# A change to a kernel

A Trainium2 kernel in Tile for eight cores. Each change is traced through the code before it is run; then its result is given, and at the end why.

## The inputs

From the reference program:

~~~python
kernel_name = 'mk_sandwich_d1_jaxref_r4_b7be8c'
~~~

The reference program's inputs, by name, type and shape, before any split over the cores:

~~~text
L0_attn_x: bfloat16 [2, 4096, 256]
L0_attn_W_in: bfloat16 [1024, 256]
L0_attn_W_x: bfloat16 [34, 512]
L0_attn_W_dt: bfloat16 [512, 1]
L0_attn_b_dt: bfloat16 [512]
L0_attn_A_log: bfloat16 [512, 16]
L0_attn_B_bias: bfloat16 [16]
L0_attn_C_bias: bfloat16 [16]
L0_attn_B_norm_w: bfloat16 [16]
L0_attn_C_norm_w: bfloat16 [16]
L0_attn_rope_freqs: bfloat16 [8]
L0_attn_D: bfloat16 [512]
L0_attn_W_out: bfloat16 [256, 512]
L0_ffn_ln1_g: bfloat16 [256]
L0_ffn_ln1_b: bfloat16 [256]
L0_ffn_w1: bfloat16 [1024, 256]
L0_ffn_b1: bfloat16 [1024]
L0_ffn_ln2_g: bfloat16 [1024]
L0_ffn_ln2_b: bfloat16 [1024]
L0_ffn_w2: bfloat16 [256, 1024]
L0_ffn_b2: bfloat16 [256]
~~~

## The kernel

This version passes the check below. Parts that the changes do not touch are left out, as marked.

~~~python
import contextlib
import numpy as np
import concourse.bass as bass
from concourse import mybir
A = mybir.AluOpType
F = mybir.ActivationFunctionType
bf = mybir.dt.bfloat16
f32 = mybir.dt.float32
i32 = mybir.dt.int32
X = mybir.AxisListType.X
ENG = mybir.EngineType
NT = 9
NC = 1088
NP = 1090
SBS = [(0, 6), (6, 9)]
HALO = [48, 24, 24, 24] + [12] * 12
DECAY = 16.7
PIECES = [(64, 576), (576, 1088), (0, 64)]
def col(t):
    return 0 if t == 0 else 64 + 128 * (t - 1)
def input_shard_spec():
    return {}
def kernel(tc, ins, outs):
    nc = tc.nc
    V, S, G, T = nc.vector, nc.scalar, nc.gpsimd, nc.tensor
# ... lines 26 to 36 left out
    P = es.enter_context(tc.sbuf_pool(name="P", bufs=1))
    DR = es.enter_context(tc.tile_pool(name="DR", bufs=1, space=bass.MemoryType.DRAM))
    QF = es.enter_context(tc.sbuf_pool(name="QF", bufs=1))
    fs = contextlib.ExitStack()
    FP = fs.enter_context(tc.sbuf_pool(name="FP", bufs=1))
    F2 = fs.enter_context(tc.sbuf_pool(name="F2", bufs=3))
    PF = fs.enter_context(tc.psum_pool(name="PF", bufs=7))
    PW = fs.enter_context(tc.psum_pool(name="PW", bufs=1))
    def mm():
        return PF.tile([128, 512], f32, name="mm", tag="mm")
    def mmb():
        return PF.tile([128, 1024], bf, name="mmb", tag="mm")
    xt = P.tile([128, NT, 256], bf, name="xt")
# ... lines 50 to 54 left out
    fl = P.tile([128, 10], f32, name="fl")
    nc.sync.dma_start(out=fl[:], in_=ftab[bass.ds(pid, 1), :, :].rearrange("o p f -> (o p) f"))
    def vec(name, n, pool=P, eng=nc.sync):
        t = pool.tile([128, n], bf, name="v_" + name)
        eng.dma_start(out=t[:], in_=ins[name][:].rearrange("(c p) -> p c", p=128))
        return t
    def bc(name, o, eng=nc.sync):
        a = ins[name][:]
        eng.dma_start(out=o, in_=a.unsqueeze(0).to_broadcast([128, a.shape[0]]))
    Alog = FP.tile([128, 4, 16], bf, name="Alog")
    nc.scalar.dma_start(out=Alog[:], in_=ins["L0_attn_A_log"][:, :].rearrange("(c p) s -> p c s", p=128))
    WinT = FP.tile([128, 2, 1024], bf, name="WinT")
    nc.scalar.dma_start_transpose(WinT[:], ins["L0_attn_W_in"][:, :])
    w1T = FP.tile([128, 2, 1024], bf, name="w1T")
    w2T = FP.tile([128, 8, 256], bf, name="w2T")
    WoT = P.tile([128, 4, 256], bf, name="WoT")
# ... lines 71 to 73 left out
    wxn = FP.tile([34, 512], bf, name="wxn")
    nc.gpsimd.dma_start(out=wxn[:], in_=ins["L0_attn_W_x"][:, :])
    wdt = FP.tile([128, 4], bf, name="wdt")
# ... lines 77 to 79 left out
    g1 = vec("L0_ffn_ln1_g", 2, FP)
    be1 = vec("L0_ffn_ln1_b", 2, FP)
    be2 = vec("L0_ffn_ln2_b", 8, FP)
    b1 = vec("L0_ffn_b1", 8, FP)
    bias32 = FP.tile([128, 32], bf, name="bias32")
    nw32 = FP.tile([128, 32], bf, name="nw32")
# ... lines 86 to 89 left out
    frq = FP.tile([128, 8], bf, name="frq")
    bc("L0_attn_rope_freqs", frq[:])
    Dd = vec("L0_attn_D", 4, FP)
    b2b = FP.tile([128, 256], bf, name="b2b")
    bc("L0_ffn_b2", b2b[:])
    ident = P.tile([128, 128], bf, name="ident")
    onesb = P.tile([128, 128], bf, name="onesb")
    V.memset(onesb[:], 1.0)
    G.affine_select(out=ident[:], in_=onesb[:], pattern=[[1, 128]], compare_op=A.is_equal, fill=0.0, base=0, channel_multiplier=-1)
    mhalf = P.tile([128, 32], f32, name="mhalf")
    V.memset(mhalf[:], -0.5)
    phalf = P.tile([128, 32], f32, name="phalf")
    V.memset(phalf[:], 0.5)
    onesf = P.tile([128, 128], f32, name="onesf")
    V.memset(onesf[:], 1.0)
    o512f = FP.tile([128, 128], f32, name="o512f")
    V.memset(o512f[:], 1.0 / 512)
    tri = FP.tile([128, 128], f32, name="tri")
    G.affine_select(out=tri[:], in_=onesf[:], pattern=[[1, 128]], compare_op=A.is_ge, fill=0.0, base=0, channel_multiplier=-1)
    ntop = FP.tile([128, 128], f32, name="ntop")
    V.memset(ntop[:], 0.0)
    V.memset(ntop[0:64, :], -1.0)
    o512 = FP.tile([128, 1], bf, name="o512")
    V.memset(o512[:], 1.0 / 512)
    xz = FP.tile([128, 256], bf, name="xz")
    V.memset(xz[:], 0.0)
    o1024 = P.tile([128, 128], bf, name="o1024")
    V.memset(o1024[:], 1.0 / 1024)
    xp = P.tile([128, 4, NP], bf, name="xp")
    sz = P.tile([128, 4, NP], bf, name="sz")
    dt16 = P.tile([128, 4, NP], bf, name="dt16")
    at = ax = QF.tile([128, 4, NP], bf, name="at", tag="qa")
    rr = QF.tile([128, 4, NP], bf, name="rr", tag="qb")
    rx = QF.tile([128, 4, NP], bf, name="rx", tag="qc")
    G.memset(dt16[:, :, NC:NP], 0.0)
    G.memset(rr[:, :, NC:NP], 0.0)
    mx = FP.tile([128, NT + 1], f32, name="mx")
    V.memset(mx[:, 0:1], 0.0)
    hl = P.tile([128, 64], f32, name="hl")
    V.memset(hl[:], 0.0)
    WxT = FP.tile([128, 4, 34], bf, name="WxT")
    WxB = FP.tile([128, 4, 2, 128], bf, name="WxB")
    wdtf = FP.tile([128, 4], f32, name="wdtf")
    bdtf = FP.tile([128, 4], f32, name="bdtf")
    def rpow(o, i, n, scale, eps, half, pool):
        t = pool.tile([128, 32], f32, name="rpt")
        V.tensor_scalar(t[:, 0:n], i, scale, eps, A.mult, A.add)
        G.tensor_tensor(o, t[:, 0:n], half[:, 0:n], A.pow)
    ms_ = tc.manual_schedule(engines={ENG.Activation, ENG.PE, ENG.Pool})
# ... lines 139 to 141 left out
    warm = PW.tile([128, 512], f32, name="warm", tag="mw")
    for _ in range(22):
        T.matmul(warm[:, 0:256], o1024[:], xz[:], start=True, stop=True)
    Ac = P.tile([128, 64], f32, name="Ac")
    S.activation(Ac[:], Alog[:].rearrange("p c s -> p (c s)"), F.Exp)
    epst = FP.tile([128, 1], f32, name="epst")
    V.memset(epst[:], 1e-5)
    S.preload_act_table(F.Sqrt)
    st = FP.tile([128, NT, 6], f32, name="st")
    mv = FP.tile([128, NT, 2], f32, name="mv")
    sd = FP.tile([128, NT], f32, name="sd")
    rs = FP.tile([128, NT], f32, name="rs")
    xnT = FP.tile([128, 2, NP], bf, name="xnT")
    V.memset(mv[:, 0, :], 1.0)
    def ln_stats(g_):
        for j in g_:
            q = 64 if j == 0 else 128
            V.bn_stats(st[0:q, j, :], xt[0:q, j, :])
            if j != g_[0]:
                i = g_[g_.index(j) - 1]
                q = 64 if i == 0 else 128
                V.bn_aggr(mv[0:q, i, :], st[0:q, i, :])
        q = 64 if g_[-1] == 0 else 128
        V.bn_aggr(mv[0:q, g_[-1], :], st[0:q, g_[-1], :])
    def ln_apply(js):
        p = mmb()
        o = 0
        for j in js:
            q = 64 if j == 0 else 128
            xn = F2.tile([128, 256], bf, name="xn")
            V.tensor_scalar(xn[0:q, :], xt[0:q, j, :], mv[0:q, j, 0:1], rs[0:q, j:j + 1], A.subtract, A.mult)
            for k in range(2):
                T.transpose(p[:, k * 512 + o:k * 512 + o + q], xn[0:q, k * 128:(k + 1) * 128], ident[0:q, 0:q])
            o += q
        pv = p[:].rearrange("p (k c) -> p k c", k=2)[:, :, 0:o]
        S.activation(xnT[:, :, col(js[0]):col(js[0]) + o], pv, F.Identity)
    def proj(e0, a, b):
        n = b - a
        r = []
        if n == 64:
            p = mm()
            for e in range(4):
                for k in range(2):
                    T.matmul(p[:, e * 64:(e + 1) * 64], WinT[:, k, (e0 + e) * 128:(e0 + e + 1) * 128], xnT[:, k, a:b], start=k == 0, stop=k == 1)
            return [p]
        for e in range(4):
            p = mm()
            for k in range(2):
                T.matmul(p[:, 0:n], WinT[:, k, (e0 + e) * 128:(e0 + e + 1) * 128], xnT[:, k, a:b], start=k == 0, stop=k == 1)
            r.append(p)
        return r
    def psilu(ps_, dst, a, b, es_=range(4)):
        if b - a == 64:
            S.activation(dst[:, :, a:b], ps_[0][:, 0:256].rearrange("p (e n) -> p e n", e=4), F.Silu)
            return
        for e in es_:
            S.activation(dst[:, e, a:b], ps_[e][:, 0:b - a], F.Silu)
    def heat(n):
        for _ in range(n):
            T.matmul(warm[:, 0:256], o1024[:], xz[:], start=True, stop=True)
    absw = FP.tile([128, 4], f32, name="absw")
    def abs_sum(w, o):
        for i in range(2):
            V.tensor_reduce(absw[:, o + i:o + i + 1], w[:, i * 1024:(i + 1) * 1024], axis=X, op=A.add, apply_absolute_value=True)
    ln_stats((1, 2, 3, 4))
    S.activation(sd[:, 1:5], mv[:, 1:5, 1], F.Sqrt, bias=epst[:])
    V.bn_stats(st[:, 5, :], xt[:, 5, :])
    V.reciprocal(rs[:, 1:5], sd[:, 1:5])
    ln_apply((1, 2, 3, 4))
    pt = mmb()
    for c in range(4):
        T.transpose(pt[:, c * 34:(c + 1) * 34], wxn[:, c * 128:(c + 1) * 128], ident[0:34, 0:34])
    heat(8)
    px0 = proj(0, *PIECES[0])
    ln_stats((5, 6, 7, 8, 0))
    S.activation(sd[:, 5:9], mv[:, 5:9, 1], F.Sqrt, bias=epst[:])
    S.activation(sd[:, 0:1], mv[:, 0:1, 1], F.Sqrt, bias=epst[:])
    S.preload_act_table(F.Silu)
    V.tensor_copy(wdtf[:], wdt[:])
    V.tensor_copy(bdtf[:], bdt[:])
    V.reciprocal(rs[:, 5:9], sd[:, 5:9])
    V.reciprocal(rs[:, 0:1], sd[:, 0:1])
    V.tensor_scalar(rs[0:64, 0:1], rs[0:64, 0:1], fl[0:64, 1:2], None, A.mult)
    psilu(px0, xp, *PIECES[0], es_=(0, 1))
    ln_apply((5, 6, 7, 8))
    ln_apply((0,))
    psilu(px0, xp, *PIECES[0], es_=(2, 3))
    V.tensor_copy(WxT[:].rearrange("p c s -> p (c s)"), pt[:, 0:136])
    V.tensor_copy(WxB[:], WxT[:, :, 32:34].unsqueeze(3).to_broadcast([128, 4, 2, 128]))
    V.tensor_scalar(Ac[:], Ac[:], -1.0, -1e-4, A.mult, A.min)
    px1 = proj(0, *PIECES[1])
    psilu(px1, xp, *PIECES[1])
    abs_sum(w2T[:].rearrange("p a b -> p (a b)"), 2)
    abs_sum(w1T[:].rearrange("p a b -> p (a b)"), 0)
    W1g = P.tile([128, 2, 1024], bf, name="W1g")
    W2c = P.tile([128, 8, 257], bf, name="W2c")
    b1p = P.tile([128, 8], f32, name="b1p")
    cbc = P.tile([128, 256], f32, name="cbc")
    m1s = P.tile([128, 2], f32, name="m1s")
    t1 = FP.tile([128, 2, 1024], bf, name="t1")
    t2 = P.tile([128, 8, 256], bf, name="t2")
    w2x = FP.tile([128, 8, 256], bf, name="w2x")
    thr = FP.tile([128, 4], f32, name="thr")
    diagD = P.tile([128, 4, 128], bf, name="diagD")
    def pw():
        return PW.tile([128, 512], f32, name="mw", tag="mw")
    def flat(t):
        return t[:].rearrange("p a b -> p (a b)")
    def tern(src, tmp, tn, idx, eng=V):
        eng.tensor_scalar(tmp, src, thr[:, 2 + idx:3 + idx], None, A.is_lt)
        eng.tensor_scalar(tn, src, thr[:, idx:idx + 1], None, A.is_gt)
        eng.tensor_tensor(tn, tn, tmp, A.subtract)
    be2b = FP.tile([128, 8, 128], bf, name="be2b")
    g2f = P.tile([128, 8], f32, name="g2f")
    Ddf = P.tile([128, 4], f32, name="Ddf")
    g1f = FP.tile([128, 2], f32, name="g1f")
    G.tensor_copy(be2b[:], be2[:].unsqueeze(2).to_broadcast([128, 8, 128]))
    psilu(proj(0, *PIECES[2]), xp, *PIECES[2])
    th = FP.tile([128, NC], f32, name="th")
    lam = P.tile([128, NC], bf, name="lam")
    acc = FP.tile([128, 8], f32, name="acc")
    frqf = FP.tile([128, 8], f32, name="frqf")
    pds = []
    for a, b in PIECES:
        pl = mm()
        for c in range(4):
            T.matmul(pl[:, 0:b - a], WxB[:, c, 1, :], xp[:, c, a:b], start=c == 0, stop=c == 3)
        S.activation(th[:, a:b], pl[:, 0:b - a], F.Tanh, scale=0.5)
        pd = mm()
        for c in range(4):
            T.matmul(pd[:, 0:b - a], WxB[:, c, 0, :], xp[:, c, a:b], start=c == 0, stop=c == 3)
        pds.append(pd)
    for i, (a, b) in enumerate(PIECES):
        for c in range(4):
            S.activation(dt16[:, c, a:b], pds[i][:, 0:b - a], F.Softplus, scale=wdtf[:, c:c + 1], bias=bdtf[:, c:c + 1], **({"accum_out": acc[:, i * 4 + c:i * 4 + c + 1]} if i < 2 else {}))
    S.activation(frqf[:], frq[:], F.Softplus)
    p = pw()
    T.matmul(p[:, 0:4], onesf[:], absw[:], start=True, stop=True)
    V.tensor_copy(Ddf[:], Dd[:])
    V.tensor_copy(g1f[:], g1[:])
    V.tensor_reduce(m1s[:], p[:, 0:4].rearrange("p (a b) -> p a b", b=2), axis=X, op=A.add)
    V.tensor_scalar(m1s[:], m1s[:], 1.0 / 262144, 1e-5, A.mult, A.max)
    V.tensor_scalar(thr[:, 0:2], m1s[:], 0.5, None, A.mult)
    V.tensor_scalar(thr[:, 2:4], m1s[:], -0.5, None, A.mult)
    V.tensor_scalar(g2f[:], g2[:], m1s[:, 1:2], None, A.mult)
    V.memset(W2c[:, :, 256:257], 1.0)
    tern(flat(w2T)[:, 0:1024], flat(w2x)[:, 0:1024], flat(t2)[:, 0:1024], 1, G)
    V.tensor_scalar(lam[:], th[:], 0.5, 0.5, A.mult, A.add)
    V.tensor_tensor(lam[:, 64:65], lam[:, 64:65], fl[:, 0:1], A.max)
    RT = P.tile([128, NT, 34], bf, name="RT")
    bn = FP.tile([128, NT, 32], f32, name="bn")
    sq = FP.tile([128, NT, 32], f32, name="sq")
    ms = FP.tile([128, 2 * NT], f32, name="ms")
    r2 = FP.tile([128, 2 * NT], f32, name="r2")
    ps = mm()
    for j in range(NT):
        for c in range(4):
            T.matmul(ps[:, j * 32:j * 32 + 32], xp[:, c, col(j):col(j) + 128], WxT[:, c, 0:32], start=c == 0, stop=c == 3)
    V.tensor_tensor(bn[:], ps[:, 0:NT * 32].rearrange("p (j s) -> p j s", s=32), bias32[:].unsqueeze(1).to_broadcast([128, NT, 32]), A.add)
    V.tensor_tensor(sq[:], bn[:], bn[:], A.mult)
    V.tensor_reduce(ms[:], sq[:].rearrange("p j (b s) -> p (j b) s", b=2), axis=X, op=A.add)
    rpow(r2[:], ms[:], 2 * NT, 1.0 / 16, float(np.finfo(np.float32).eps), mhalf, F2)
    V.tensor_tensor(bn[:], bn[:], nw32[:].unsqueeze(1).to_broadcast([128, NT, 32]), A.mult)
    lb = lam[:].unsqueeze(1)
    def products(a, b, la, lz, eng):
        eng.tensor_tensor(at[:, :, a:b], dt16[:, :, a:b], lb[:, :, a:b].to_broadcast([128, 4, b - a]), A.mult)
        eng.tensor_tensor(rr[:, :, a:b], dt16[:, :, a:b], at[:, :, a:b], A.subtract)
    def products2(a, b, la, lz, eng):
        eng.tensor_tensor(rx[:, :, la:lz], rr[:, :, la + 1:lz + 1], xp[:, :, la:lz], A.mult)
        eng.tensor_tensor(ax[:, :, a:b], at[:, :, a:b], xp[:, :, a:b], A.mult)
    for i in range(2):
        tern(w1T[:, i, :], W1g[:, i, :], t1[:, i, :], 0)
    for k in range(2):
        V.tensor_scalar(W1g[:, k, :], t1[:, k, :], g1f[:, k:k + 1], None, A.mult)
    tern(flat(w2T)[:, 1024:2048], flat(w2x)[:, 1024:2048], flat(t2)[:, 1024:2048], 1)
    products(64, 576, 64, 575, V)
    accr = FP.tile([128, 1], f32, name="accr")
    V.tensor_reduce(accr[:], acc[:], axis=X, op=A.add)
    ptot = mm()
    T.matmul(ptot[:, 0:1], o512f[:], accr[:], start=True, stop=True)
    tot = P.tile([128, 1], f32, name="tot")
    V.tensor_copy(tot[:], ptot[:, 0:1])
    tots = P.tile([128, 8, 1], f32, name="tots")
    with tc.collective(replica_groups=[list(range(8))], shared_outs=[tots[:]], sems=1) as cc:
        (recv,) = cc.sems
        inc = cc.remote_dma_broadcast_einops(tots[:], tot[:], remote_sem=recv, repeat="R p f -> S p R f")
        cc.wait_inc(recv, inc, acquire=[tots[:]])
    win = FP.tile([128, 3, 4], f32, name="win")
    wa = FP.tile([128, 4, 16], f32, name="wa")
    worst = FP.tile([128, 1], f32, name="worst")
    isbad = FP.tile([128, 1], f32, name="isbad")
    badi = P.tile([1, 1], i32, name="badi")
    Av = Ac[:].rearrange("p (c s) -> p c s", s=16)
    for i, (h, s0, s1) in enumerate(((48, 0, 1), (24, 1, 4), (12, 4, 16))):
        V.tensor_reduce(win[:, i, :], dt16[:, :, 64 - h:64], axis=X, op=A.add)
        V.tensor_tensor(wa[:, :, s0:s1], Av[:, :, s0:s1], win[:, i, :].unsqueeze(2).to_broadcast([128, 4, s1 - s0]), A.mult)
    V.tensor_reduce(worst[:], wa[:].rearrange("p c s -> p (c s)"), axis=X, op=A.max)
    V.tensor_scalar(isbad[:], worst[:], -DECAY, fl[:, 1:2], A.is_gt, A.mult)
    pbad = mm()
    T.matmul(pbad[0:1, 0:1], onesf[:, 0:1], isbad[:], start=True, stop=True)
    V.tensor_copy(badi[:], pbad[0:1, 0:1])
    pm = mm()
    for j in list(range(1, NT)) + [0]:
        for c in range(4):
            T.matmul(pm[:, j:j + 1], dt16[:, c, col(j):col(j) + 128], o512[:], start=c == 0, stop=c == 3)
    md = FP.tile([128, NT], f32, name="md")
    V.tensor_scalar(frqf[:], frqf[:], float(1 / (2 * np.pi)), None, A.mult)
    V.tensor_copy(md[:], pm[:, 0:NT])
    V.tensor_tensor_scan(mx[:, 1:NT], onesf[:, 0:NT - 1], md[:, 1:NT], 0.0, A.mult, A.add)
    pc = PW.tile([128, 512], f32, name="mw", tag="mw")
    T.matmul(pc[:, 0:NT], tri[:], md[:], start=True, stop=False)
    T.matmul(pc[:, 1:NT], onesf[:], mx[:, 0:NT - 1], start=False, stop=False)
    T.matmul(pc[:, 0:1], ntop[:], md[:, 0:1], start=False, stop=True)
    pz0 = proj(4, *PIECES[0])
    psilu(pz0, sz, *PIECES[0])
    pz1 = proj(4, *PIECES[1])
    psilu(pz1, sz, *PIECES[1])
    products2(64, 576, 64, 575, V)
    products(0, 64, 0, 64, V)
    products2(0, 64, 0, 64, V)
    MG = float(1.5 * 2 ** 23)
    dg = P.tile([128, NT, 17, 128], bf, name="dg")
    md_.__exit__(None, None, None)
    def exact_state():
        FB = ff.enter_context(tc.sbuf_pool(name="FB", bufs=1))
        G_ = FB.tile([128, 64], f32, name="fG")
        cum0 = FB.tile([128, 1], f32, name="fcum")
        first = FB.tile([128, 1], f32, name="ffirst")
# ... lines 370 to 373 left out
        with tc.For_i(0, (me % 4) * 16, 1) as i:
            B1 = 65
            xb = FB.tile([128, 256], bf, name="fx")
            nc.sync.dma_start(out=xb[0:B1, :], in_=x[bass.ds(nc.s_assert_within((me - me % 4) * 1024 + i * 64, 0, 7104), B1), :])
            fst = FB.tile([128, 6], f32, name="fst")
            fmv = FB.tile([128, 2], f32, name="fmv")
            fr = FB.tile([128, 1], f32, name="fr")
            V.bn_stats(fst[0:B1, :], xb[0:B1, :])
            V.bn_aggr(fmv[0:B1, :], fst[0:B1, :])
            S.activation(fr[0:B1, :], fmv[0:B1, 1:2], F.Sqrt, bias=epst[0:B1, :])
            V.reciprocal(fr[0:B1, :], fr[0:B1, :])
            fxn = FB.tile([128, 256], bf, name="fxn")
            V.tensor_scalar(fxn[0:B1, :], xb[0:B1, :], fmv[0:B1, 0:1], fr[0:B1, :], A.subtract, A.mult)
            p = mmb()
            for k in range(2):
                T.transpose(p[:, k * 128:k * 128 + B1], fxn[0:B1, k * 128:(k + 1) * 128], ident[0:B1, 0:B1])
            fxT = FB.tile([128, 2, 128], bf, name="fxT")
            V.tensor_copy(fxT[:, :, 0:B1], p[:, 0:256].rearrange("p (k c) -> p k c", k=2)[:, :, 0:B1])
            p = mm()
            for e in range(4):
                for k in range(2):
                    T.matmul(p[:, e * 128:e * 128 + B1], WinT[:, k, e * 128:(e + 1) * 128], fxT[:, k, 0:B1], start=k == 0, stop=k == 1)
            fxp = FB.tile([128, 4, 128], bf, name="fxp")
            S.activation(fxp[:, :, 0:B1], p[:].rearrange("p (e n) -> p e n", e=4)[:, :, 0:B1], F.Silu)
            p = mm()
            for h in range(2):
                for c in range(4):
                    T.matmul(p[:, h * 128:h * 128 + B1], WxB[:, c, h, :], fxp[:, c, 0:B1], start=c == 0, stop=c == 3)
            fla = FB.tile([128, 128], f32, name="fla")
            S.activation(fla[:, 0:B1], p[:, 128:128 + B1], F.Tanh, scale=0.5)
            V.tensor_scalar(fla[:, 0:B1], fla[:, 0:B1], 0.5, 0.5, A.mult, A.add)
            V.tensor_tensor(fla[:, 0:1], fla[:, 0:1], first[:], A.max)
            V.memset(first[:], 0.0)
            fdt = FB.tile([128, 4, 128], bf, name="fdt")
            for c in range(4):
                S.activation(fdt[:, c, 0:B1], p[:, 0:B1], F.Softplus, scale=wdtf[:, c:c + 1], bias=bdtf[:, c:c + 1])
            fat = FB.tile([128, 4, 128], bf, name="fat")
            frr = FB.tile([128, 4, 128], bf, name="frr")
            V.tensor_tensor(fat[:, :, 0:B1], fdt[:, :, 0:B1], fla[:, 0:B1].unsqueeze(1).to_broadcast([128, 4, B1]), A.mult)
            V.tensor_tensor(frr[:, :, 0:B1], fdt[:, :, 0:B1], fat[:, :, 0:B1], A.subtract)
            V.tensor_tensor(fat[:, :, 0:64], fat[:, :, 0:64], fxp[:, :, 0:64], A.mult)
            frx = FB.tile([128, 4, 64], bf, name="frx")
            V.tensor_tensor(frx[:], frr[:, :, 1:65], fxp[:, :, 0:64], A.mult)
            p = mm()
            for c in range(4):
                T.matmul(p[0:64, c * 128:(c + 1) * 128], fat[:, c, 0:64], ident[:], start=True, stop=False)
                T.matmul(p[0:64, c * 128:(c + 1) * 128], frx[:, c, :], ident[:], start=False, stop=True)
            fwT = FB.tile([64, 512], bf, name="fwT")
            S.activation(fwT[:], p[0:64, :], F.Identity)
            p = mm()
            for c in range(4):
                T.matmul(p[0:64, 0:16], fxp[:, c, 0:64], WxT[:, c, 0:16], start=c == 0, stop=c == 3)
            for c in range(4):
                T.matmul(p[0:64, 16:17], fdt[:, c, 0:64], o512[:], start=c == 0, stop=c == 3)
            fmd = FB.tile([64, 1], f32, name="fmd")
            V.tensor_copy(fmd[:], p[0:64, 16:17])
            fb = FB.tile([64, 16], f32, name="fb")
            V.tensor_tensor(fb[:], p[0:64, 0:16], bias32[0:64, 0:16], A.add)
            p = mm()
            T.matmul(p[0:64, 0:1], tri[0:64, 0:64], fmd[:], start=True, stop=True)
            T.matmul(p[:, 1:2], onesf[0:64, :], fmd[:], start=True, stop=True)
            fcu = FB.tile([64, 1], f32, name="fcu")
            V.tensor_tensor(fcu[:], p[0:64, 0:1], cum0[0:64, :], A.add)
            V.tensor_tensor(cum0[:], cum0[:], p[:, 1:2], A.add)
            fsq = FB.tile([64, 16], f32, name="fsq")
            fms = FB.tile([64, 1], f32, name="fms")
# ... lines 440 to 444 left out
            fan = FB.tile([64, 2, 8], f32, name="fan")
            fkk = FB.tile([64, 2, 8], f32, name="fkk")
            fsc = FB.tile([64, 2, 8], f32, name="fsc")
            V.tensor_scalar(fan[:, 0], frqf[0:64, :], fcu[:], None, A.mult)
            V.tensor_scalar(fan[:, 1], fan[:, 0], 0.25, None, A.add)
            V.tensor_scalar(fkk[:], fan[:], MG, MG, A.add, A.subtract)
            V.tensor_tensor(fan[:], fan[:], fkk[:], A.subtract)
            S.activation(fsc[:], fan[:], F.Sin, scale=float(2 * np.pi * (1 - 2e-7)))
            fq = [FB.tile([64, 8], f32, name=f"fq{t}") for t in range(4)]
            f2 = fb[:].rearrange("p (s t) -> p s t", t=2)
# ... lines 455 to 458 left out
            fR = FB.tile([64, 16], bf, name="fR")
            fo = fR[:].rearrange("p (s t) -> p s t", t=2)
            V.tensor_tensor(fo[:, :, 0], fq[0][:], fq[1][:], A.subtract)
            V.tensor_tensor(fo[:, :, 1], fq[2][:], fq[3][:], A.add)
            fdg = FB.tile([64, 16, 64], bf, name="fdg")
            G.affine_select(out=fdg[:], in_=fR[:].unsqueeze(2).to_broadcast([64, 16, 64]), pattern=[[0, 16], [1, 64]], compare_op=A.is_equal, fill=0.0, base=0, channel_multiplier=-1)
            for c in range(4):
                fg = FB.tile([128, 16, 64], bf, name="fg")
                for h in range(2):
                    p = mm()
                    for s in range(8):
                        k = c * 16 + h * 8 + s
                        T.matmul(p[:, s * 64:(s + 1) * 64], fwT[:, c * 128:(c + 1) * 128], fdg[:, h * 8 + s, :], start=True, stop=True)
                        fE = FB.tile([128, 64], f32, name="fE")
                        S.activation(fE[:], fdt[:, c, 0:64], F.Exp, scale=Ac[:, k:k + 1])
                        V.tensor_tensor_scan(fg[:, h * 8 + s, :], fE[:], p[:, s * 64:(s + 1) * 64], G_[:, k:k + 1], A.mult, A.add)
                V.tensor_copy(G_[:, c * 16:(c + 1) * 16], fg[:, :, 63])
# ... lines 476 to 484 left out
    pmk = FP.tile([128, 8], f32, name="pmk")
    V.tensor_tensor(pmk[:], fl[:, 2:10], tots[:].rearrange("p r o -> p (r o)"), A.mult)
    off = FP.tile([128, 1], f32, name="off")
    V.tensor_reduce(off[:], pmk[:], axis=X, op=A.add)
    ang = FP.tile([128, 2, NT, 8], f32, name="ang")
    kk = FP.tile([128, 2, NT, 8], f32, name="kk")
    V.scalar_tensor_tensor(ang[:, 0], pc[:, 0:NT].unsqueeze(2).to_broadcast([128, NT, 8]), off[:], frqf[:].unsqueeze(1).to_broadcast([128, NT, 8]), A.add, A.mult)
    V.tensor_scalar(ang[:, 1], ang[:, 0], 0.25, None, A.add)
    V.tensor_scalar(kk[:], ang[:], MG, MG, A.add, A.subtract)
    V.tensor_tensor(ang[:], ang[:], kk[:], A.subtract)
    wT = P.tile([128, NT, 512], bf, name="wT")
    rT = P.tile([128, NT, 512], bf, name="rT")
    def wt(j, p):
        q = 64 if j == 0 else 128
        js = slice(col(j), col(j) + q)
        for c in range(4):
            T.matmul(p[0:q, c * 128:(c + 1) * 128], ax[:, c, js], ident[:], start=True, stop=False)
            T.matmul(p[0:q, c * 128:(c + 1) * 128], rx[:, c, js], ident[:], start=False, stop=True)
        S.activation(wT[0:q, j, :], p[0:q, :], F.Identity)
    def rt(js, p):
        for i, j in enumerate(js):
            for c in range(4):
                T.transpose(p[:, i * 512 + c * 128:i * 512 + (c + 1) * 128], rx[:, c, col(j):col(j) + 128], ident[:])
        S.activation(rT[:, js[0]:js[0] + len(js), :].rearrange("p j d -> p (j d)"), p[:, 0:len(js) * 512], F.Identity)
    for j in (1, 2, 3):
        wt(j, mm())
    sc = FP.tile([128, 2, NT, 8], f32, name="sc")
    S.activation(sc[:], ang[:], F.Sin, scale=float(2 * np.pi * (1 - 2e-7)))
    cb1 = mm()
    for m in range(8):
        for k in range(2):
            T.matmul(cb1[:, m:m + 1], t1[:, k, m * 128:(m + 1) * 128], be1[:, k:k + 1], start=k == 0, stop=k == 1)
    for m in range(8):
        T.matmul(cb1[:, 256:512], be2b[:, m, :], t2[:, m, :], start=m == 0, stop=m == 7)
    V.scalar_tensor_tensor(b1p[:], cb1[:, 0:8], m1s[:, 0:1], b1[:], A.mult, A.add)
    V.scalar_tensor_tensor(cbc[:], cb1[:, 256:512], m1s[:, 1:2], b2b[:], A.mult, A.add)
    bv = bn[:].rearrange("p j (b s) -> p (j b) s", b=2)
    V.tensor_tensor(bv, bv, r2[:].unsqueeze(2).to_broadcast([128, 2 * NT, 16]), A.mult)
    cb = FP.tile([128, NT, 16], f32, name="cb")
    V.scalar_tensor_tensor(cb[:], bn[:, :, 0:16], -1.0, bn[:, :, 16:32], A.mult, A.mult)
    m1 = FP.tile([128, NT, 2, 8], f32, name="m1")
    m2 = FP.tile([128, NT, 2, 8], f32, name="m2")
    m3 = FP.tile([128, NT, 2, 8], f32, name="m3")
    m4 = FP.tile([128, NT, 2, 8], f32, name="m4")
    bq = bn[:].rearrange("p j (b s t) -> p j b s t", b=2, t=2)
    ev, od = bq[:, :, :, :, 0], bq[:, :, :, :, 1]
    cs = sc[:, 1].unsqueeze(2).to_broadcast([128, NT, 2, 8])
    sn = sc[:, 0].unsqueeze(2).to_broadcast([128, NT, 2, 8])
    rB = RT[:, :, 0:16].rearrange("p j (s t) -> p j s t", t=2)
    rC = RT[:, :, 17:33].rearrange("p j (s t) -> p j s t", t=2)
    V.tensor_tensor(m1[:], ev, cs, A.mult)
    V.tensor_tensor(m2[:], od, sn, A.mult)
    V.tensor_tensor(m3[:], ev, sn, A.mult)
    V.tensor_tensor(m4[:], od, cs, A.mult)
    V.tensor_tensor(rB[:, :, :, 0], m1[:, :, 0], m2[:, :, 0], A.subtract)
    V.tensor_tensor(rB[:, :, :, 1], m3[:, :, 0], m4[:, :, 0], A.add)
    V.tensor_tensor(rC[:, :, :, 0], m1[:, :, 1], m2[:, :, 1], A.subtract)
    V.tensor_tensor(rC[:, :, :, 1], m3[:, :, 1], m4[:, :, 1], A.add)
    products(576, 705, 575, 704, V)
    products2(576, 705, 575, 704, V)
    def diag(j, s0, s1):
        G.affine_select(out=dg[:, j, s0:s1, :], in_=RT[:, j, s0:s1].unsqueeze(2).to_broadcast([128, s1 - s0, 128]), pattern=[[0, s1 - s0], [1, 128]], compare_op=A.is_equal, fill=0.0, base=0, channel_multiplier=-1)
    for s0 in (0, 2):
        for j in (0, 1, 2):
            V.tensor_tensor(dg[:, j, s0:s0 + 2, :], ident[:].unsqueeze(1).to_broadcast([128, 2, 128]), RT[:, j, s0:s0 + 2].unsqueeze(2).to_broadcast([128, 2, 128]), A.mult)
        for j in (3, 4, 5):
            diag(j, s0, s0 + 2)
    cbr = FP.tile([128, NT], f32, name="cbr")
    V.tensor_reduce(cbr[:], cb[:], axis=X, op=A.add)
    V.tensor_copy(RT[:, :, 16], cbr[:])
    cdr = DR.tile([16, 1024], bf, name="cdr")
    ct = FP.tile([16, 1024], bf, name="ct")
    p = mmb()
    for j in range(8):
        T.transpose(p[0:16, j * 128:(j + 1) * 128], RT[:, j + 1, 17:33], ident[:])
    V.tensor_copy(ct[:], p[0:16, :])
    nc.sync.dma_start(out=cdr[:, :], in_=ct[:])
# ... lines 562 to 564 left out
    for j in (4, 5, 0):
        wt(j, mm())
    md_.__exit__(None, None, None)
    fs.close()
    Q = es.enter_context(tc.sbuf_pool(name="Q", bufs=1, reuse_waits="tile"))
    R2 = es.enter_context(tc.sbuf_pool(name="R2", bufs=2, reuse_waits="tile"))
    R3 = es.enter_context(tc.sbuf_pool(name="R3", bufs=3, reuse_waits="tile"))
    PV = es.enter_context(tc.psum_pool(name="PV", bufs=2, reuse_waits="tile"))
    PY = es.enter_context(tc.psum_pool(name="PY", bufs=1, reuse_waits="tile"))
    PS = es.enter_context(tc.psum_pool(name="PS", bufs=2, reuse_waits="tile"))
    W0 = col(SBS[0][1])
    def banks(a, b):
        r = []
        while a < b:
            e = min(b, (a // 512 + 1) * 512)
            r.append((a, e))
            a = e
        return r
    YG = [None, None]
    class Block:
        def __init__(self, bi):
            self.bi = bi
            t0, t1 = SBS[bi]
            self.t0, self.t1 = t0, t1
            self.c0, self.c1 = col(t0), col(t1)
            self.n = self.c1 - self.c0
            self.m0 = 64 if bi == 0 else 0
            self.nm = self.n - self.m0
            self.ta = max(t0, 1)
            self.Cb = {}
            self.ys = [None] * 4
            self.gs = {}
            self.es = {}
            self.made = 0
        def load_c(self, s0):
            c = self.Cb[s0] = R2.tile([128, 4, W0 - 64], bf, name="Cb", bufs=5)
            a = self.c0 + self.m0 - 64
            nc.sync.dma_start(out=c[:, :, 0:self.nm], in_=cdr[s0:s0 + 4, a:a + self.nm].unsqueeze(0).to_broadcast([128, 4, self.nm]))
        def accumulate(self, i):
            c, s0 = i // 4, (i % 4) * 4
            nm, m0, c0 = self.nm, self.m0, self.c0
            if s0 == 0:
                y = self.ys[c] = PY.tile([128, 1024], f32, name="y")
                for a, b in banks(0, nm):
                    T.matmul(y[:, a:b], diagD[:, c, :], xp[:, c, c0 + m0 + a:c0 + m0 + b], start=True, stop=False)
                for j in range(self.ta, self.t1):
                    a = col(j) - c0 - m0
                    T.matmul(y[:, a:a + 128], rT[:, j, c * 128:(c + 1) * 128], dg[:, j, 16, :], start=False, stop=False)
            y, g = self.ys[c], self.gs.pop(i)
# ... lines 614 to 616 left out
            if s0 == 12:
                V.tensor_tensor(YG[self.bi][:, c, 0:nm], y[:, 0:nm], sz[:, c, c0 + m0:self.c1], A.mult)
        def decay(self, k):
            bi, n = self.bi, self.n
            for t in range(self.made, min(k + 1 + (0 if bi == 0 else 3), 64)):
                b0 = 64 - HALO[t % 16] if bi == 0 else 0
                if bi == 0:
                    E = R3.tile([128, W0], f32, name="E")
                else:
                    E = R3.tile([128, n], f32, name="E1", bufs=5)
                S.activation(E[:, b0:n], dt16[:, t // 16, self.c0 + b0:self.c1], F.Exp, scale=Ac[:, t:t + 1])
                self.es[t] = E
                self.made = t + 1
            return self.es.pop(k)
        def group(self, i, mid, slot):
            bi, n, m0, c0 = self.bi, self.n, self.m0, self.c0
            c, s0 = i // 4, (i % 4) * 4
            cs_ = slice(c * 128, (c + 1) * 128)
            vo = 64 if bi == 0 else 0
            if c == 0:
                self.load_c(s0)
            g = self.gs[i] = R3.tile([128, 4, W0], bf, name="g")
            for s in range(s0, s0 + 4):
                k = c * 16 + s
                b0 = 64 - HALO[s] if bi == 0 else 0
                v = PV.tile([128, 1024], f32, name="v")
                if bi == 0:
                    T.matmul(v[:, vo + b0:vo + 64], wT[0:64, 0, cs_], dg[0:64, 0, s, b0:64], start=True, stop=True)
                for j in range(self.ta, self.t1):
                    a = col(j) - c0 + vo
                    T.matmul(v[:, a:a + 128], wT[:, j, cs_], dg[:, j, s, :], start=True, stop=True)
                E = self.decay(k)
                V.tensor_tensor_scan(g[:, s - s0, b0:n], E[:, b0:n], v[:, vo + b0:vo + n], hl[:, k:k + 1], A.mult, A.add)
# ... lines 650 to 652 left out
            if bi == 0:
                V.tensor_copy(hl[:, c * 16 + s0:c * 16 + s0 + 4], g[:, :, n - 1])
            eng = V if (bi, i) == (len(SBS) - 1, 15) else G
            eng.tensor_tensor(g[:, :, m0:n], g[:, :, m0:n], self.Cb[s0][:, :, 0:self.nm], A.mult)
    def tail(bi):
        yg = YG[bi]
        t0, t1 = SBS[bi]
# ... lines 660 to 663 left out
        def small(name, *shape):
            return R2.tile([128] + list(shape), f32, name=name)
        def mm():
            return PS.tile([128, 512], f32, name="mm", tag="mm")
        xu = QF.tile([128, 2, N0, 256], f32, name="xu", tag="qb")
        x1, u = xu[:, 0], xu[:, 1]
        xm = QF.tile([128, 2, N0 * 256], bf, name="xm", tag="qc")
# ... lines 671 to 699 left out
        xns = R2.tile([128, N0, 256], bf, name="xns", bufs=1)
# ... lines 701 to 704 left out
        for j0 in range(0, nt, 4):
            j1 = min(j0 + 4, nt)
            p = PS.tile([128, 1024], bf, name="mmb", tag="mm")
# ... lines 708 to 715 left out
        a = QF.tile([128, 8, N0 * 128], bf, name="a", tag="qa")
# ... lines 717 to 727 left out
        sm = R2.tile([128, 10, N0], f32, name="sm")
        jk = R2.tile([128, 128], bf, name="jk")
# ... lines 730 to 748 left out
        N = slice(0, nt)
# ... lines 750 to 761 left out
        if bi == 0:
            every = DR.tile([8, nt, 128, 256], bf, name=f"every{bi}")
# ... lines 764 to 766 left out
        with tc.collective(replica_groups=[list(range(8))], shared_outs=[every[:] if bi == 0 else dst], sems=1) as cc:
            (recv,) = cc.sems
            cc.remote_dma_broadcast_einops(dst, mine[:, 0:nt, :], remote_sem=recv, repeat="R p j d -> S p R j d")
            for _ in range(4):
                yield
            cc.wait_inc(recv, 16, acquire=[every[:] if bi == 0 else dst])
        if bi == 0:
            nc.sync.dma_start(out=out.rearrange("(r j p) d -> r (j p d)", r=8, p=128)[:, (t0 - 1) * 32768:(t1 - 1) * 32768], in_=every[:].rearrange("r j p d -> r (j p d)"))
# ... lines 775 to 778 left out
    def l_diag():
        for c in range(4):
            S.activation(diagD[:, c, :], ident[:], F.Identity, scale=Ddf[:, c:c + 1])
    def l_w2():
        for m in range(8):
            S.activation(t2[:, m, :], t2[:, m, :], F.Identity, scale=g2f[:, m:m + 1])
    nmw = P.tile([128, 256], bf, name="nmw")
    def l_mean():
        p = PS.tile([128, 512], f32, name="mm", tag="mm")
        for m in range(8):
            T.matmul(p[:, 0:256], o1024[:], t2[:, m, :], start=m == 0, stop=m == 7)
        S.activation(nmw[:], p[:, 0:256], F.Identity, scale=-1.0)
    def l_w2c(m):
        p = PS.tile([128, 512], f32, name="mm", tag="mm")
        for i in range(2):
            T.matmul(p[:, i * 256:(i + 1) * 256], ident[:], t2[:, m + i, :], start=True, stop=False)
            T.matmul(p[:, i * 256:(i + 1) * 256], ident[:], nmw[:], start=False, stop=True)
        S.activation(W2c[:, m:m + 2, 0:256], p[:].rearrange("p (a b) -> p a b", a=2), F.Identity)
    def mmq(dt_=f32):
        return PS.tile([128, 512 if dt_ is f32 else 1024], dt_, name="mmq", tag="mm")
# ... lines 799 to 806 left out
    def late_mul(out, x0, x1):
        return lambda: G.tensor_tensor(out, x0, x1, A.mult)
# ... lines 809 to 812 left out
        prod.append(lambda hs=hs: G.tensor_tensor(rr[:, hs, e0 + 1:e1], dt16[:, hs, e0 + 1:e1], at[:, hs, e0 + 1:e1], A.subtract))
# ... lines 814 to 824 left out
    YG[0] = Q.tile([128, 4, col(SBS[0][1]) - 64], bf, name="yg0")
    YG[1] = Q.tile([128, 4, NC - col(SBS[1][0])], bf, name="yg1")
    with contextlib.nullcontext():
        side = [iter(())]
        def slot():
            next(side[0], None)
        for q in range(32):
            blk, i = blocks[q // 16], q % 16
            def mid():
                if q >= 2:
                    blocks[(q - 2) // 16].accumulate((q - 2) % 16)
                if q == 17:
                    side[0] = tail(0)
# ... lines 838 to 851 left out
~~~

## The check

Each version is built for the chip and then run in the instruction-level simulator with its race detector on. The run must end, and the outputs must be finite and agree with the reference within bounds. A version can fail by a data race, a semaphore race, a deadlock, NaN or inf, wrong values, a read of memory that it has not written, or a refusal by the build. The simulator fills memory that was never written with NaN and refuses most reads of bytes that still belong to an earlier tile. Tile gives a tile its slot at its first write; tiles of one tag take their slots in the order in which the code first writes them, while other ready work may be reordered; a deadlock over slots is found when the kernel is built.

## Change 1, to the kernel above

~~~diff
--- before.py
+++ after.py
@@ -197,8 +197,9 @@
         for e in es_:
             S.activation(dst[:, e, a:b], ps_[e][:, 0:b - a], F.Silu)
     def heat(n):
+        w = mm()
         for _ in range(n):
-            T.matmul(warm[:, 0:256], o1024[:], xz[:], start=True, stop=True)
+            T.matmul(w[:, 0:256], o1024[:], xz[:], start=True, stop=True)
     absw = FP.tile([128, 4], f32, name="absw")
     def abs_sum(w, o):
         for i in range(2):
@@ -261,8 +262,19 @@
     lam = P.tile([128, NC], bf, name="lam")
     acc = FP.tile([128, 8], f32, name="acc")
     frqf = FP.tile([128, 8], f32, name="frqf")
-    pds = []
-    for a, b in PIECES:
+    RT = P.tile([128, NT, 34], bf, name="RT")
+    bn = FP.tile([128, NT, 32], f32, name="bn")
+    sq = FP.tile([128, NT, 32], f32, name="sq")
+    ms = FP.tile([128, 2 * NT], f32, name="ms")
+    r2 = FP.tile([128, 2 * NT], f32, name="r2")
+    lb = lam[:].unsqueeze(1)
+    def products(a, b, la, lz, eng):
+        eng.tensor_tensor(at[:, :, a:b], dt16[:, :, a:b], lb[:, :, a:b].to_broadcast([128, 4, b - a]), A.mult)
+        eng.tensor_tensor(rr[:, :, a:b], dt16[:, :, a:b], at[:, :, a:b], A.subtract)
+    def products2(a, b, la, lz, eng):
+        eng.tensor_tensor(rx[:, :, la:lz], rr[:, :, la + 1:lz + 1], xp[:, :, la:lz], A.mult)
+        eng.tensor_tensor(ax[:, :, a:b], at[:, :, a:b], xp[:, :, a:b], A.mult)
+    def gates(k, a, b):
         pl = mm()
         for c in range(4):
             T.matmul(pl[:, 0:b - a], WxB[:, c, 1, :], xp[:, c, a:b], start=c == 0, stop=c == 3)
@@ -270,15 +282,12 @@
         pd = mm()
         for c in range(4):
             T.matmul(pd[:, 0:b - a], WxB[:, c, 0, :], xp[:, c, a:b], start=c == 0, stop=c == 3)
-        pds.append(pd)
-    for i, (a, b) in enumerate(PIECES):
-        for c in range(4):
-            S.activation(dt16[:, c, a:b], pds[i][:, 0:b - a], F.Softplus, scale=wdtf[:, c:c + 1], bias=bdtf[:, c:c + 1], **({"accum_out": acc[:, i * 4 + c:i * 4 + c + 1]} if i < 2 else {}))
-    S.activation(frqf[:], frq[:], F.Softplus)
+        return pd
+    pds = [gates(0, *PIECES[0])]
+    V.tensor_copy(Ddf[:], Dd[:])
+    V.tensor_copy(g1f[:], g1[:])
     p = pw()
     T.matmul(p[:, 0:4], onesf[:], absw[:], start=True, stop=True)
-    V.tensor_copy(Ddf[:], Dd[:])
-    V.tensor_copy(g1f[:], g1[:])
     V.tensor_reduce(m1s[:], p[:, 0:4].rearrange("p (a b) -> p a b", b=2), axis=X, op=A.add)
     V.tensor_scalar(m1s[:], m1s[:], 1.0 / 262144, 1e-5, A.mult, A.max)
     V.tensor_scalar(thr[:, 0:2], m1s[:], 0.5, None, A.mult)
@@ -286,39 +295,39 @@
     V.tensor_scalar(g2f[:], g2[:], m1s[:, 1:2], None, A.mult)
     V.memset(W2c[:, :, 256:257], 1.0)
     tern(flat(w2T)[:, 0:1024], flat(w2x)[:, 0:1024], flat(t2)[:, 0:1024], 1, G)
-    V.tensor_scalar(lam[:], th[:], 0.5, 0.5, A.mult, A.add)
+    V.tensor_scalar(lam[:, 64:576], th[:, 64:576], 0.5, 0.5, A.mult, A.add)
     V.tensor_tensor(lam[:, 64:65], lam[:, 64:65], fl[:, 0:1], A.max)
-    RT = P.tile([128, NT, 34], bf, name="RT")
-    bn = FP.tile([128, NT, 32], f32, name="bn")
-    sq = FP.tile([128, NT, 32], f32, name="sq")
-    ms = FP.tile([128, 2 * NT], f32, name="ms")
-    r2 = FP.tile([128, 2 * NT], f32, name="r2")
+    pds.append(gates(1, *PIECES[1]))
+    pds.append(gates(2, *PIECES[2]))
+    for i, (a, b) in enumerate(PIECES):
+        for c in range(4):
+            S.activation(dt16[:, c, a:b], pds[i][:, 0:b - a], F.Softplus, scale=wdtf[:, c:c + 1], bias=bdtf[:, c:c + 1], **({"accum_out": acc[:, i * 4 + c:i * 4 + c + 1]} if i < 2 else {}))
+    S.activation(frqf[:], frq[:], F.Softplus)
     ps = mm()
     for j in range(NT):
         for c in range(4):
             T.matmul(ps[:, j * 32:j * 32 + 32], xp[:, c, col(j):col(j) + 128], WxT[:, c, 0:32], start=c == 0, stop=c == 3)
+    tern(w1T[:, 0, :], W1g[:, 0, :], t1[:, 0, :], 0)
+    V.tensor_scalar(lam[:, 576:NC], th[:, 576:NC], 0.5, 0.5, A.mult, A.add)
+    V.tensor_scalar(lam[:, 0:64], th[:, 0:64], 0.5, 0.5, A.mult, A.add)
     V.tensor_tensor(bn[:], ps[:, 0:NT * 32].rearrange("p (j s) -> p j s", s=32), bias32[:].unsqueeze(1).to_broadcast([128, NT, 32]), A.add)
     V.tensor_tensor(sq[:], bn[:], bn[:], A.mult)
     V.tensor_reduce(ms[:], sq[:].rearrange("p j (b s) -> p (j b) s", b=2), axis=X, op=A.add)
     rpow(r2[:], ms[:], 2 * NT, 1.0 / 16, float(np.finfo(np.float32).eps), mhalf, F2)
     V.tensor_tensor(bn[:], bn[:], nw32[:].unsqueeze(1).to_broadcast([128, NT, 32]), A.mult)
-    lb = lam[:].unsqueeze(1)
-    def products(a, b, la, lz, eng):
-        eng.tensor_tensor(at[:, :, a:b], dt16[:, :, a:b], lb[:, :, a:b].to_broadcast([128, 4, b - a]), A.mult)
-        eng.tensor_tensor(rr[:, :, a:b], dt16[:, :, a:b], at[:, :, a:b], A.subtract)
-    def products2(a, b, la, lz, eng):
-        eng.tensor_tensor(rx[:, :, la:lz], rr[:, :, la + 1:lz + 1], xp[:, :, la:lz], A.mult)
-        eng.tensor_tensor(ax[:, :, a:b], at[:, :, a:b], xp[:, :, a:b], A.mult)
-    for i in range(2):
-        tern(w1T[:, i, :], W1g[:, i, :], t1[:, i, :], 0)
-    for k in range(2):
-        V.tensor_scalar(W1g[:, k, :], t1[:, k, :], g1f[:, k:k + 1], None, A.mult)
-    tern(flat(w2T)[:, 1024:2048], flat(w2x)[:, 1024:2048], flat(t2)[:, 1024:2048], 1)
+    pz = proj(4, *PIECES[0])
+    tern(w1T[:, 1, :], W1g[:, 1, :], t1[:, 1, :], 0)
     products(64, 576, 64, 575, V)
+    products2(64, 576, 64, 575, V)
+    heat(60)
     accr = FP.tile([128, 1], f32, name="accr")
     V.tensor_reduce(accr[:], acc[:], axis=X, op=A.add)
-    ptot = mm()
+    ptot = PW.tile([128, 512], f32, name="mw", tag="mw")
     T.matmul(ptot[:, 0:1], o512f[:], accr[:], start=True, stop=True)
+    pm = ptot[:, 64:64 + NT]
+    for j in list(range(1, NT)) + [0]:
+        for c in range(4):
+            T.matmul(pm[:, j:j + 1], dt16[:, c, col(j):col(j) + 128], o512[:], start=c == 0, stop=c == 3)
     tot = P.tile([128, 1], f32, name="tot")
     V.tensor_copy(tot[:], ptot[:, 0:1])
     tots = P.tile([128, 8, 1], f32, name="tots")
@@ -340,25 +349,21 @@
     pbad = mm()
     T.matmul(pbad[0:1, 0:1], onesf[:, 0:1], isbad[:], start=True, stop=True)
     V.tensor_copy(badi[:], pbad[0:1, 0:1])
-    pm = mm()
-    for j in list(range(1, NT)) + [0]:
-        for c in range(4):
-            T.matmul(pm[:, j:j + 1], dt16[:, c, col(j):col(j) + 128], o512[:], start=c == 0, stop=c == 3)
     md = FP.tile([128, NT], f32, name="md")
     V.tensor_scalar(frqf[:], frqf[:], float(1 / (2 * np.pi)), None, A.mult)
-    V.tensor_copy(md[:], pm[:, 0:NT])
+    V.tensor_copy(md[:], pm)
     V.tensor_tensor_scan(mx[:, 1:NT], onesf[:, 0:NT - 1], md[:, 1:NT], 0.0, A.mult, A.add)
     pc = PW.tile([128, 512], f32, name="mw", tag="mw")
     T.matmul(pc[:, 0:NT], tri[:], md[:], start=True, stop=False)
     T.matmul(pc[:, 1:NT], onesf[:], mx[:, 0:NT - 1], start=False, stop=False)
     T.matmul(pc[:, 0:1], ntop[:], md[:, 0:1], start=False, stop=True)
-    pz0 = proj(4, *PIECES[0])
-    psilu(pz0, sz, *PIECES[0])
-    pz1 = proj(4, *PIECES[1])
-    psilu(pz1, sz, *PIECES[1])
-    products2(64, 576, 64, 575, V)
+    products(576, 705, 575, 704, G)
+    products2(576, 705, 575, 704, G)
+    psilu(pz, sz, *PIECES[0])
+    pz = proj(4, *PIECES[1])
     products(0, 64, 0, 64, V)
     products2(0, 64, 0, 64, V)
+    tern(flat(w2T)[:, 1024:2048], flat(w2x)[:, 1024:2048], flat(t2)[:, 1024:2048], 1)
     MG = float(1.5 * 2 ** 23)
     dg = P.tile([128, NT, 17, 128], bf, name="dg")
     md_.__exit__(None, None, None)
@@ -506,18 +511,18 @@
             for c in range(4):
                 T.transpose(p[:, i * 512 + c * 128:i * 512 + (c + 1) * 128], rx[:, c, col(j):col(j) + 128], ident[:])
         S.activation(rT[:, js[0]:js[0] + len(js), :].rearrange("p j d -> p (j d)"), p[:, 0:len(js) * 512], F.Identity)
+    sc = FP.tile([128, 2, NT, 8], f32, name="sc")
+    S.preload_act_table(F.Sin)
     for j in (1, 2, 3):
         wt(j, mm())
-    sc = FP.tile([128, 2, NT, 8], f32, name="sc")
     S.activation(sc[:], ang[:], F.Sin, scale=float(2 * np.pi * (1 - 2e-7)))
+    psilu(pz, sz, *PIECES[1])
     cb1 = mm()
     for m in range(8):
         for k in range(2):
             T.matmul(cb1[:, m:m + 1], t1[:, k, m * 128:(m + 1) * 128], be1[:, k:k + 1], start=k == 0, stop=k == 1)
     for m in range(8):
         T.matmul(cb1[:, 256:512], be2b[:, m, :], t2[:, m, :], start=m == 0, stop=m == 7)
-    V.scalar_tensor_tensor(b1p[:], cb1[:, 0:8], m1s[:, 0:1], b1[:], A.mult, A.add)
-    V.scalar_tensor_tensor(cbc[:], cb1[:, 256:512], m1s[:, 1:2], b2b[:], A.mult, A.add)
     bv = bn[:].rearrange("p j (b s) -> p (j b) s", b=2)
     V.tensor_tensor(bv, bv, r2[:].unsqueeze(2).to_broadcast([128, 2 * NT, 16]), A.mult)
     cb = FP.tile([128, NT, 16], f32, name="cb")
@@ -540,8 +545,6 @@
     V.tensor_tensor(rB[:, :, :, 1], m3[:, :, 0], m4[:, :, 0], A.add)
     V.tensor_tensor(rC[:, :, :, 0], m1[:, :, 1], m2[:, :, 1], A.subtract)
     V.tensor_tensor(rC[:, :, :, 1], m3[:, :, 1], m4[:, :, 1], A.add)
-    products(576, 705, 575, 704, V)
-    products2(576, 705, 575, 704, V)
     def diag(j, s0, s1):
         G.affine_select(out=dg[:, j, s0:s1, :], in_=RT[:, j, s0:s1].unsqueeze(2).to_broadcast([128, s1 - s0, 128]), pattern=[[0, s1 - s0], [1, 128]], compare_op=A.is_equal, fill=0.0, base=0, channel_multiplier=-1)
     for s0 in (0, 2):
@@ -549,6 +552,10 @@
             V.tensor_tensor(dg[:, j, s0:s0 + 2, :], ident[:].unsqueeze(1).to_broadcast([128, 2, 128]), RT[:, j, s0:s0 + 2].unsqueeze(2).to_broadcast([128, 2, 128]), A.mult)
         for j in (3, 4, 5):
             diag(j, s0, s0 + 2)
+    V.scalar_tensor_tensor(b1p[:], cb1[:, 0:8], m1s[:, 0:1], b1[:], A.mult, A.add)
+    V.scalar_tensor_tensor(cbc[:], cb1[:, 256:512], m1s[:, 1:2], b2b[:], A.mult, A.add)
+    for k in range(2):
+        V.tensor_scalar(W1g[:, k, :], t1[:, k, :], g1f[:, k:k + 1], None, A.mult)
     cbr = FP.tile([128, NT], f32, name="cbr")
     V.tensor_reduce(cbr[:], cb[:], axis=X, op=A.add)
     V.tensor_copy(RT[:, :, 16], cbr[:])
~~~

### Trace

1. Hunks in order.
 - `heat` allocates `w = mm()` (tag mm, pool PF, 7 slots) and stops writing `warm` (tag mw, pool PW, 1 slot).
 - `RT`, `bn`, `sq`, `ms`, `r2`, `lb`, `products` and `products2` are declared earlier. The `PIECES` loop becomes `gates(k, a, b)`, returning `pd`; two small copies move above `pw()`.
 - `lam` is written in three column ranges; `gates` 1 and 2 and all Softplus calls come after the first. The w1 `tern` calls are split, and the z projection of piece 0 goes before `products(64, 576)`. `products2(64, 576)` follows at once, then `heat(60)`. `ptot` moves to tag mw, and `pm` becomes columns 64 to 72 of it.
 - `pm = mm()` disappears. The 576 to 705 products go to Pool before `exact_state`. The second `pz` is computed there but not evacuated, and the second w2 `tern` moves later.
 - After `exact_state`: `sc` is declared earlier, with a Sin preload, and `psilu(pz, sz, *PIECES[1])` comes after Sin.
 - `b1p`, `cbc` and the final `W1g` writes move below the diagonal builds; the old V products go.

2. `heat`: does an unread `w` hold a slot? Its only accessors are matmuls on PE, so its release follows the last one. Operands are `o1024[:]` (128x128) and `xz[:]` (128x256), output 256 fp32, inside one bank. All are set long before. At `heat(8)` the mm tiles are `pt`, `w`, four of `px0`, one `ln_apply((5, 6, 7, 8))`, one `ln_apply((0,))`: eight for 7 slots. `w` is finished before `px0` is complete on PE, so the eighth tile has a place. Even if it had to take the slot of `pt`, the reader `V.tensor_copy(WxT..., pt[:, 0:136])` needs no later PE work. No cycle.

3. Tag mw, one slot: `warm`, `p = pw()`, `ptot`, `pc`. `warm` now ends with the 22 warm-up matmuls. `p` is read last by the `m1s` reduce. `ptot` is read by the `tot` copy and the `md` copy. `pc` is first written by `T.matmul(pc[:, 0:NT], tri[:], md[:]...)`, which needs `md` anyway. The chain runs forward only.

4. Does `pm` inside `ptot` break accumulation? The Trainium skill's PSUM page says a first matmul clears the has-written bits of the whole bank over its quadrants, but not the data. `ptot[:, 0:1]` is one matmul with start and stop. Each `pm[:, j:j + 1]` group finishes c = 0..3 before the next j, so j = 1, then j = 5, then j = 0 each start with no other group open. Cleared bits hurt only a later accumulation into an earlier column, and there is none. Columns 64 to 72 lie apart from column 0. The `tot` copy comes after the `pm` matmuls in the code and reads the same tile, so Tile orders VectorE and PE on that bank.

5. Gates and slots. Tiles written: pl0, pd0, pl1, pd1, pl2, pd2, `ps` (seven), then four `pz`, then `w`, then `pbad`. The pl tiles are released by Tanh on ACT. Softplus releases pd0 to pd2 and follows Tanh 2, whose matmuls precede the `pz` matmuls on PE. So the `pz` tiles wait on ACT work that needs nothing from `pz`. `pbad` needs one slot after that; `ps` is released by the V add into `bn`. `psilu(pz, sz, *PIECES[0])` frees four before the second `pz` needs its slots. The rebinding `pz = proj(4, *PIECES[1])` follows the use of the first list.

6. `p = pw()` now runs before the other gates. Its operand `absw` comes from `abs_sum` earlier. `m1s` and `thr` follow from that, `g2f` from that and `g2`. `Ddf` and `g1f` are still written from `Dd` and `g1`.

7. Coverage of `lam`: 64:576 from Tanh 0, 576:1088 from Tanh 1, 0:64 from Tanh 2; column 64 gets its max with `fl` after the first range. `products(64, 576)` reads 64:576, `products(0, 64)` 0:64, Pool 576:705. The printed late `rr` write begins at `e0 + 1` and reads `lam`'s product from finished columns. Every range is written before its first read.

8. Product indices. `products2(64, 576, 64, 575)`: `rx` 64..574 from `rr` 65..575, all written. Pool: `rx` 575..703 from `rr` 576..704. `products2(0, 64, 0, 64)`: `rx` 0..63 from `rr` 1..64; `rr` 64 came from the first call. `at` and `ax` are one tile, and the in-place multiply comes only after the `rr` of the same columns has been taken. No column is multiplied twice.

9. Is Pool legal there? Operands are bf16 SBUF tiles (`at`, `rr`, `rx`, `dt16`, `lam`, `xp`), no PSUM. `late_mul` already puts multiplies on `G`, and a broadcast is an access pattern with step 0. On cross-core order the skill's GPSIMD page warns only when one Pool instruction reads partitions another core wrote; these read the same partitions, elementwise. Readers on PE, `wt(4)` (columns 448..575, including `rx` 575) and `wt(5)`, are on the same tiles, so Tile adds the waits.

10. Second `pz` across `exact_state`: four PF slots stay held, because the reader `psilu(pz, sz, *PIECES[1])` comes after the conditional block. Can the body starve? Its tiles go one after another: `p = mmb()` read by a copy, `p = mm()` read by Silu, and so on, including the 8 rounds of `c` and `h`. Each is consumed within the block, and one or two overlap at most. Three slots are free. Slots come from a free list at first write, so a body tile need not take a `pz` slot; a strict rotation would have made a cycle at the fourth body tile. `pc` already crosses the same block with its reader outside, so semaphores across the loop's reset are handled for a PSUM tile. The lines around the block are left out, which leaves some residue of doubt here.

11. After the block: `pz` four plus `wt(1, 2, 3)` is seven, each `wt` evacuated by ACT before `psilu`. `cb1` comes after, in the slot of an evacuated tile. `S.preload_act_table(F.Sin)` is followed by Identity in `wt`; the skill's ScalarE page puts cheap functions such as identity in every set, and the back end places a load before any activation needing one, so Silu after Sin is safe. `sz` 576..1087 is first used in the later `accumulate`.

12. Moved V work. The `tern` calls use `W1g` and `w2x` as scratch; the final `W1g` write reads `t1` and `g1f` before `fs.close()`. `cb1` reads `t1` and `t2`, both complete. `cb1` is held until `b1p` and `cbc`; V work before them needs Sin and `r2`, not a later PE tile, so no slot cycle forms. `diagD`, `W2c` and `tail` users come later still.

13. Weighing: no read without a writer, no bank conflict, no altered arithmetic. The riskiest new access is the four `pz` tiles held over `exact_state`, closed by three free slots and the one-at-a-time `p` tiles in the body. If that fails, it would be as a slot deadlock at build. The forecast is a pass.

Verdict before the run: it passes the check (chance of passing: 77 in 100).

### Result

The version deadlocked.

~~~text
concourse.bass_interp.DeadlockException: Deadlock detected!
Tile mmb_778 (needed by I-701, BassTileConditionalBlock from kernel.py::485) is waiting for a slot of tag 'mm' of pool 'PF' (bufs=7); only 4 of that tag's slots are held (by mm_666, mm_669, mm_672, mm_675), but this control-flow block can't start until as many are free as its body uses.
If the tiles on a line above must be live at the same time, raise bufs= for their tag or give some of them another tag.
Core 0, ins I-1178, InstLoadActFuncSet from kernel.py::515 deadlocked waiting for instruction I-701, BassTileConditionalBlock from kernel.py::485 to start in instruction I-1178
Core 0, ins I-1180, InstMatmult from kernel.py::506 deadlocked waiting for instruction I-701, BassTileConditionalBlock from kernel.py::485 to start in instruction I-1180
Core 0, ins I-1180, InstMatmult from kernel.py::506 deadlocked waiting for instruction I-1126, InstMatmult from kernel.py::476 to start in instruction I-1180
Core 0, ins I-1181, InstMatmult from kernel.py::507 deadlocked waiting for instruction I-1180, InstMatmult from kernel.py::506 to start in instruction I-1181
Core 0, ins I-1181, InstMatmult from kernel.py::507 deadlocked waiting for instruction I-1126, InstMatmult from kernel.py::476 to start in instruction I-1181
Core 0, ins I-1182, InstMatmult from kernel.py::506 deadlocked waiting for instruction I-1181, InstMatmult from kernel.py::507 to start in instruction I-1182
Core 0, ins I-1182, InstMatmult from kernel.py::506 deadlocked waiting for instruction I-1126, InstMatmult from kernel.py::476 to start in instruction I-1182
Core 0, ins I-1183, InstMatmult from kernel.py::507 deadlocked waiting for instruction I-1181, InstMatmult from kernel.py::507 to start in instruction I-1183
Core 0, ins I-1183, InstMatmult from kernel.py::507 deadlocked waiting for instruction I-1126, InstMatmult from kernel.py::476 to start in instruction I-1183
[cut]
~~~

## Trying a fix

The first message line says that `mmb_778`, needed by the conditional block I-701, waits for a slot of tag `mm` in pool `PF` (`bufs=7`); four are held, by `mm_666`, `mm_669`, `mm_672` and `mm_675`, so 7 - 4 = 3 are free, and the block needs more. The four are the tiles of `pz = proj(4, *PIECES[1])`: their only reader, `psilu(pz, sz, *PIECES[1])`, was moved behind the block. That reader waits for the block and the block for its slots. Step 10 counted three free slots as enough. The shown wait lines, before the cut, follow from I-701. A repair can empty all four tiles before the block; placing the reader directly after the projection does it without more PSUM. The other `mm` tiles written before the block have their readers ahead of it.

~~~diff
--- before.py
+++ after.py
@@ -362,4 +362,5 @@
     psilu(pz, sz, *PIECES[0])
     pz = proj(4, *PIECES[1])
+    psilu(pz, sz, *PIECES[1])
     products(0, 64, 0, 64, V)
     products2(0, 64, 0, 64, V)
@@ -517,5 +518,4 @@
         wt(j, mm())
     S.activation(sc[:], ang[:], F.Sin, scale=float(2 * np.pi * (1 - 2e-7)))
-    psilu(pz, sz, *PIECES[1])
     cb1 = mm()
     for m in range(8):
~~~

With Silu ahead of the block, no `mm` tile lives across it, as in the passing kernel, where both z pieces were evacuated there. The new order on ACT is piece 0, then piece 1; the first frees the slots that the second projection needs, so no new cycle arises. `pc` sits in the other pool and crossed the block before. A fault hidden behind the deadlock, in the moved Pool products or the shared `ptot` bank, remains the main risk. Chance of passing: 88 in 100.

The patched version passed the check.

The run confirms that emptying the four tiles before the block clears the deadlock; the patched version was not run on a chip. It cures the fault and keeps the early projection, but gives up holding the Silu reads until after Sin. One try sentence is too wide: "The other `mm` tiles written before the block have their readers ahead of it." The `w` tiles of `heat` have no reader; their last use is a matmul ahead of the block.

## Why change 1 failed

The deciding rule comes from the message: a control-flow block "can't start until as many are free as its body uses". The printed body takes six tiles in sequence and eight more in the `c`, `h` loop, all of this tag. The line that opens the block is left out; that the body of `exact_state` lies inside it is read from the message, which says the block needs `mmb_778`, and from the printed order. The count the builder demands is not printed, but it exceeds three. The original kernel was protected by reading `pz1` before the block.

On a chip. The build stops while the instructions are being ordered, so no program exists and nothing reaches a chip.

The trace in hindsight. Step 10 failed. It found the right four tiles and the right place, then closed with "Three slots are free" and "one or two overlap at most". It assumed that the body draws slots one at a time after the block has started. The block is scheduled as one unit and needs its slots free at its start, so it does not matter whether three slots could have served the body's tiles in turn. The overlap figure was unfounded too: the matmuls of the `c`, `h` loop read only `fwT` and `fdg`, so PE can fill several `p` tiles before the scans on VectorE have read the first.

The printed order was enough to raise the alarm: producer before `exact_state`, reader after it, and a body full of `mm()` and `mmb()` from the same `PF` tag.

Step 11 counted seven tiles after the block, a state never reached in the failing version, nor in the patched version, where the four `pz` tiles are read before the block. Step 13 named a slot deadlock at build as the way to fail, but repeated step 10's false closure. The trace named no second fault, and the patched version showed none.

To carry over. When a change leaves a tile's producer ahead of a control-flow block and its reader behind it, whichever of the two it moved, check whether the block's body uses the same tag: the held slots can leave too few free for the block to start, even where those could serve its tiles in turn.
